# A change to a kernel

A Trainium2 kernel in raw Bass. Each change is traced through the code before it is run; then its result is given, and at the end why.

## The inputs

From the reference program:

~~~python
kernel_name = 'mk_gps_d1_gnn_r8_9a4c16'
~~~

The reference program's inputs, by name, type and shape:

~~~text
x: float32 [6250, 256]
src: int32 [106250]
dst: int32 [106250]
L0_gnn_Wq: float32 [256, 256]
L0_gnn_bq: float32 [256]
L0_gnn_Wk: float32 [256, 256]
L0_gnn_bk: float32 [256]
L0_gnn_Wv: float32 [256, 256]
L0_gnn_bv: float32 [256]
L0_gnn_Wo: float32 [256, 256]
L0_gnn_bo: float32 [256]
L0_mix_Wqkv: float32 [256, 768]
L0_mix_Wproj: float32 [256, 256]
L0_mix_bproj: float32 [256]
L0_mix_ln_g: float32 [256]
L0_mix_ln_b: float32 [256]
L0_mix_Wg1: float32 [256, 64]
L0_mix_bg1: float32 [64]
L0_mix_Wg2: float32 [64, 256]
L0_mix_bg2: float32 [256]
L0_ffn_Wg: float32 [256, 8]
L0_ffn_bg: float32 [8]
L0_ffn_W1: float32 [8, 256, 512]
L0_ffn_b1: float32 [8, 512]
L0_ffn_W2: float32 [8, 512, 256]
L0_ffn_b2: float32 [8, 256]
~~~

## The kernel

This version passes the check below. Parts that the changes do not touch are left out, as marked.

~~~python
from contextlib import ExitStack, contextmanager
import concourse.bass as bass
from concourse import mybir
F32 = mybir.dt.float32
BF16 = mybir.dt.bfloat16
I32 = mybir.dt.int32
U32 = mybir.dt.uint32
ALU = mybir.AluOpType
ACT = mybir.ActivationFunctionType
AX = mybir.AxisListType.X
P = 128
N = 6250
# ... lines 13 to 16 left out
KC = C // P
NT = (N + P - 1) // P
TPG = 4
GN = TPG * P
NG = (NT + TPG - 1) // TPG
# ... lines 22 to 75 left out
def build(nc, A, out):
    ctx = ExitStack()
    with ctx:
# ... lines 79 to 84 left out
        W = dict(
# ... lines 86 to 89 left out
            x2=dram("x2_d", [NPAD, C], F32), xl=dram("x2_normed", [NPAD, C], F32),
# ... lines 91 to 94 left out
        ident = sbp("ident", [P, P], F32)
        S = {}
        s_const = sem("const_loaded")
        with nc.Block() as block:
            @block.sync
            def _(sp):
                sp.dma_start(ident[:, :], A["ident"]).then_inc(s_const, 16)
                sp.wait_ge(s_const, 16)
        ctxbd = sbp("ctxbd", [P, KC, C], F32)
# ... lines 104 to 109 left out
        with ExitStack() as qx:
            q3 = qx.enter_context(nc.sbuf_tensor("q_parts", [P, NTP, 3, C], BF16))
            with stage(nc) as sem:
                node_tables(nc, A, W, sem, ident, q3, kmax)
            with stage(nc) as sem:
                mix_context(nc, A, W, sem, ident, kmax, ctxbd)
            with ExitStack() as bx:
# ... lines 117 to 120 left out
                with stage(nc) as sem:
                    histogram(nc, A, W, sem, ident, rc, lo, hi, pos_base)
                with stage(nc) as sem:
                    sort_edges(nc, A, W, sem, ident, rc, lo, hi, pos_base)
            with stage(nc) as sem:
                load_sorted(nc, A, W, sem, ident, rowf, rowl, coli, tmap)
            with stage(nc) as sem:
                edge_scores(nc, A, W, sem, rowl, coli, tmap, q3, score)
        with stage(nc) as sem:
            softmax_edges(nc, A, W, sem, ident, rowf, score)
        first = sbp("first_expert", [P, NTP, NEXP], F32)
        second = sbp("second_expert", [P, NTP, NEXP], F32)
        with ExitStack() as ax:
# ... lines 134 to 136 left out
            with stage(nc) as sem:
                combine(nc, A, W, sem, ident, ctxbd, acc, first, second)
# ... lines 139 to 143 left out
        with stage(nc) as sem:
            route(nc, A, W, sem, ident, first, second, slot_i, slot_g, emap, weights)
        with stage(nc) as sem:
            experts(nc, A, W, sem, ident, emap, weights)
        with stage(nc) as sem:
            finish(nc, A, W, sem, slot_g, out)
def node_tables(nc, A, W, sem, ident, q3, kmax):
    with ExitStack() as cx:
# ... lines 152 to 182 left out
        pA = ps("pA", [P, 2 * C])
        pB = ps("pB", [P, 2 * C])
# ... lines 185 to 218 left out
        with nc.Block() as block:
# ... lines 220 to 269 left out
            def _(v):
# ... lines 271 to 310 left out
                def evacuate(i, j, first=False):
# ... lines 312 to 318 left out
                    v.tensor_tensor(qf[:, j, :], pA[:, 0:C], bq[:, :], ALU.add).then_inc(q_done, 1)
                    v.tensor_scalar(kvm[:, j, 0:C], pA[:, C:2 * C], vmask[:, bass.ds(TPG * i + j, 1)], None,
                                    ALU.add).then_inc(km_done, 1)
                    v.wait_ge(proj_b, TPG * i + j + 1)
                    v.tensor_tensor(kv[:, j, :], pB[:, :], bkv[:, :], ALU.add).then_inc(kv_done, 1)
# ... lines 324 to 363 left out
            def _(a):
# ... lines 365 to 370 left out
                def xn_copy(n, x):
                    a.wait_ge(xn_turned, n + 1)
                    a.copy(xnT[:, x, :, :], pT[:, :, :]).then_inc(xnT_done, 1)
# ... lines 374 to 378 left out
                def linear_v(i, j, first=False):
# ... lines 380 to 382 left out
                    a.copy(kvm[:, j, C:2 * C], pC[:, :]).then_inc(vm_read, 1)
                def middle_of_q(i):
                    a.wait_ge(q_rest, i + 1)
                    a.copy(q3[:, bass.ds(TPG * i, TPG), 1, :], qr[:, :, :]).then_inc(q_mid, 1)
                def group(i, x, first=False, last=False):
# ... lines 388 to 401 left out
                    a.copy(q3[:, bass.ds(TPG * i, TPG), 0, :], qf[:, :, :]).then_inc(q_high, 1)
# ... lines 403 to 418 left out
            def _(pe):
                def turn(dst, src, seen):
                    for j in range(TPG):
                        for k in range(KC):
                            t = pe.transpose(dst[:, k, j * P:(j + 1) * P], src[:, j, k * P:(k + 1) * P], ident[:, :])
                    t.then_inc(seen, 1)
                def project(i, x, j, first=False):
                    parts = ((pA, 0, 2 * C, proj_a, (q_done, km_done)), (pB, 2 * C, 4 * C, proj_b, (kv_done,)),
# ... lines 427 to 459 left out
def mix_context(nc, A, W, sem, ident, kmax, ctxbd):
    with ExitStack() as cx:
# ... lines 462 to 490 left out
        with nc.Block() as block:
# ... lines 492 to 510 left out
            def _(v):
# ... lines 512 to 514 left out
                for k in range(KC):
                    v.tensor_scalar(diag[:, k * P:(k + 1) * P], ident[:, :], kcol[:, k:k + 1], None,
# ... lines 517 to 532 left out
                for k in range(KC):
                    v.scalar_tensor_tensor(out=ctxbd[:, k, :], in0=pctx[:, k, 0:C], scalar=rsum[:, k:k + 1],
# ... lines 535 to 545 left out
            def _(pe):
                for k in range(KC):
                    t = pe.transpose(pk[:, k * P:(k + 1) * P], kmax[:, k * P:(k + 1) * P], ident[:, :])
# ... lines 549 to 572 left out
def histogram(nc, A, W, sem, ident, rc, lo, hi, pos_base):
# ... lines 574 to 718 left out
def sort_edges(nc, A, W, sem, ident, rc, lo, hi, pos_base):
    with ExitStack() as cx:
# ... lines 721 to 731 left out
        before = sb("before", [EL, SB_, EL], BF16)
# ... lines 733 to 758 left out
        with nc.Block() as block:
# ... lines 760 to 766 left out
            def _(v):
# ... lines 768 to 791 left out
                v.tensor_copy(idb[:, :], ident[:, :]).then_inc(idb_done, 1)
# ... lines 793 to 802 left out
            def _(a):
                def turned_copy(i):
                    a.wait_ge(turned, i + 1)
                    a.copy(oht[:, :, :], pt[:, 0:SB_, 0:EL]).then_inc(oht_done, 1)
                turned_copy(0)
                with a.Fori(0, NB) as i:
                    for s in range(SB_):
                        a.wait_ge(step, i * SB_ + s + 1)
                        a.copy(seen[:, s, :], pseen[:, 0:NT]).then_inc(snap, 1)
                        if s == 0:
                            a.copy(ohtf[:, :, :], pt[:, 0:SB_, 0:EL]).then_inc(ohtf_done, 1)
# ... lines 814 to 827 left out
            def _(pe):
# ... lines 829 to 857 left out
                pe.matmul(pseen[:, 0:NT], ident[:, :], pos_base[:, :], start=True, stop=False,
# ... lines 859 to 868 left out
def load_sorted(nc, A, W, sem, ident, rowf, rowl, coli, tmap):
    LP = ST // 8
    with ExitStack() as cx:
# ... lines 872 to 891 left out
        with nc.Block() as block:
# ... lines 893 to 917 left out
            def _(pe):
                pe.wait_ge(lf_done, 2)
                for k, dst in ((0, pr), (1, pc)):
                    for c in range(8):
                        t = pe.transpose(dst[:, c, 0:LP], lf[:, k, c, :], ident[0:LP, 0:LP])
                t.then_inc(turned, 1)
def edge_scores(nc, A, W, sem, rowl, coli, tmap, q3, score):
    with ExitStack() as cx:
# ... lines 926 to 949 left out
        with nc.Block() as block:
            @block.sync
            def _(sp):
                sp.dma_start(iota[:, :], A["iota"]).then_inc(c_in, 16)
                sp.dma_start(idf[:, :], A["ident"]).then_inc(c_in, 16)
# ... lines 955 to 997 left out
            def _(a):
                with a.Fori(0, NHB // 2) as i:
                    for x in range(2):
                        a.wait_ge(turned, 2 * i + x + 1)
                        a.copy(oht[:, x, :, :], pt[:, x, 0:HB * P].rearrange("p (s n) -> p s n", s=HB)).then_inc(oht_done, 1)
# ... lines 1003 to 1032 left out
def softmax_edges(nc, A, W, sem, ident, rowf, score):
    L = GPC * P
    G = 5
    with ExitStack() as cx:
# ... lines 1037 to 1042 left out
        cut = sb("cut", [P, L + 1])
# ... lines 1044 to 1080 left out
        with nc.Block() as block:
# ... lines 1082 to 1162 left out
            def _(a):
                with a.Fori(0, GPC // G) as i:
                    a.wait_ge(turned, i + 1)
                    a.copy(st_s[:, :, :, :], s_view[:, bass.ds(i * G, G), :, :]).then_inc(s_staged, 1)
                    a.wait_ge(turned, i + 2)
                    a.copy(sT[:, bass.ds(i * G * P, G * P)].rearrange("p (g e) -> p g e", g=G),
# ... lines 1169 to 1172 left out
                a.copy(st_s[:, :, :, :].rearrange("p g c h -> p g (c h)"),
                       fwd[:, 0:G * P].rearrange("p (g e) -> p g e", g=G)).then_inc(staged2, 1)
                with a.Fori(0, GPC // G - 1) as i:
                    a.wait_ge(turned2, i + 1)
                    a.copy(st_s[:, :, :, :].rearrange("p g c h -> p g (c h)"),
                           fwd[:, bass.ds((i + 1) * G * P, G * P)].rearrange("p (g e) -> p g e", g=G)).then_inc(staged2, 1)
            @block.tensor
            def _(pe):
                with pe.Fori(0, GPC // G) as i:
                    pe.wait_ge(s_staged, i + 1)
                    pe.wait_ge(rows_staged, i + 1)
                    for g in range(G):
                        pe.transpose(p_s[:, g, :], st_s[:, g, :, :].rearrange("p c h -> p (c h)"), ident[:, :])
                        t = pe.transpose(p_r[:, g, :], st_r[:, g, :, :].rearrange("p c h -> p (c h)"), ident[:, :])
# ... lines 1187 to 1189 left out
                with pe.Fori(0, GPC // G) as i:
                    pe.wait_ge(staged2, i + 1)
                    for g in range(G):
                        t = pe.transpose(p_s[:, g, :], st_s[:, g, :, :].rearrange("p c h -> p (c h)"), ident[:, :])
# ... lines 1194 to 1196 left out
def aggregate(nc, A, W, sem, rowl, coli, tmap, score, acc):
    with ExitStack() as cx:
# ... lines 1199 to 1217 left out
        with nc.Block() as block:
# ... lines 1219 to 1232 left out
            def _(a):
                def put(i, x, first=False):
# ... lines 1235 to 1237 left out
                    a.copy(w[:, x, :, C:C + H], score[:, bass.ds(hb * HB, HB), :]).then_inc(p_put, 1)
# ... lines 1239 to 1306 left out
def combine(nc, A, W, sem, ident, ctxbd, acc, first, second):
    with ExitStack() as cx:
# ... lines 1309 to 1328 left out
        qmT = sb("qmT", [P, KC, GN])
# ... lines 1330 to 1343 left out
        xl = sb("xl", [P, TPG, C])
        xlT = sb("xlT", [P, KC, GN])
# ... lines 1346 to 1350 left out
        pA = ps("pA", [P, KC, GN])
        pB = ps("pB", [P, KC, GN])
# ... lines 1353 to 1355 left out
        names = ["w_in", "t_in", "x_in", "bsum_done", "qm_ps", "qm_done", "o_ps", "hg_ps", "hg_done", "g_ps", "g_done", "pr_done",
                 "z_done", "rz_done", "gn_done", "gn_turned", "gnT_done", "y_ps", "xb_done", "x2_done", "stats", "aggr", "var",
                 "std", "rstd", "xl_done", "xl_turned", "xlT_done", "gs_ps", "gs_done", "top_done", "tidx_done", "tif_done",
# ... lines 1359 to 1362 left out
        with nc.Block() as block:
            @block.sync
            def _(sp):
                for dst, n in wnames:
                    full = dst[:, :, :] if len(dst.shape) == 3 else dst[:, :]
                    sp.dma_start(full, A[n]).then_inc(s["w_in"], 16)
                def load_turned(i):
                    sp.dma_start(xnT[:, :, :], W["xnT"][:, :, bass.ds(i * GN, GN)]).then_inc(s["t_in"], 16)
                    sp.dma_start(xmT[:, :, :], W["xmT"][:, :, bass.ds(i * GN, GN)]).then_inc(s["t_in"], 16)
                def load_x(i):
                    sp.dma_start(xg[:, :, :], rows(A["x"], i)).then_inc(s["x_in"], 16)
                def store(i):
                    sp.wait_ge(s["x2_done"], TPG * i + TPG)
                    sp.wait_ge(s["xl_done"], TPG * i + TPG)
                    sp.dma_start(rows(W["x2"], i), x2[:, :, :]).then_inc(s["stored"], 16)
                    sp.dma_start(rows(W["xl"], i), xl[:, :, :]).then_inc(s["stored"], 16)
                def next_inputs(i):
                    sp.wait_ge(s["xb_done"], i + 1)
                    load_x(i + 1)
                load_turned(0)
                load_x(0)
                sp.wait_ge(s["zero_done"], 1)
                for n in range(XFILL):
                    sp.dma_start(W["xs"][n * XROWS:(n + 1) * XROWS, :].rearrange("(p t) c -> p t c", p=P),
                                 zero[:, :, :]).then_inc(s["xs_filled"], 16)
                sp.wait_ge(s["hg_ps"], 1)
                load_turned(1)
                next_inputs(0)
                with sp.Fori(1, NG - 1) as i:
                    sp.wait_ge(s["hg_ps"], i + 1)
                    load_turned(i + 1)
                    store(i - 1)
                    next_inputs(i)
                store(NG - 2)
                store(NG - 1)
                sp.wait_ge(s["stored"], 32 * NG)
                sp.wait_ge(s["xs_filled"], 16 * XFILL)
            @block.vector
            def _(v):
                v.wait_ge(s["w_in"], 16 * len(wnames))
                v.tensor_tensor(bsum[:, :], bo[:, :], bpr[:, :], ALU.add).then_inc(s["bsum_done"], 1)
                v.wait_ge(s["bsum_done"], 1)
                want_stats = counter(v, "x2_stats_want", TPG)
                want_gs = counter(v, "scores_want", 1)
                want_top = counter(v, "top_want", TPG)
                def graph_out(i, first=False):
                    v.tensor_scalar(z[:, :, :], acc[:, bass.ds(i * TPG, TPG), C:C + H], 1e-30, None,
                                    ALU.max).then_inc(s["z_done"], 1)
                    v.wait_ge(s["z_done"], i + 1)
                    if not first:
                        v.wait_ge(s["gn_done"], TPG * i)
                        v.wait_ge(s["gn_turned"], i)
                    v.reciprocal(rz[:, :, :], z[:, :, :]).then_inc(s["rz_done"], 1)
                    v.wait_ge(s["rz_done"], i + 1)
                    for j in range(TPG):
                        v.tensor_tensor(gn[:, j, :].rearrange("p (d h) -> p d h", h=H),
                                        acc[:, bass.ds(i * TPG + j, 1), 0:C].rearrange("p o (d h) -> p (o d) h", h=H),
                                        bc(rz[:, j, :].unsqueeze(1), [P, D, H]), ALU.mult).then_inc(s["gn_done"], 1)
                def gated(i):
                    v.wait_ge(s["o_ps"], i + 1)
                    v.wait_ge(s["g_done"], KC * i + KC)
                    v.tensor_tensor(prT[:, :, :], pB[:, :, :], gT[:, :, :], ALU.mult).then_inc(s["pr_done"], 1)
                def biased_x(i):
                    v.wait_ge(s["x_in"], 16 * i + 16)
                    v.tensor_tensor(xb[:, :, :], xg[:, :, :], bc(bsum[:, :].unsqueeze(1), [P, TPG, C]), ALU.add)\
                     .then_inc(s["xb_done"], 1)
                def sums_and_norm(i, first=False, last=False):
                    if not first:
                        v.wait_ge(s["stored"], 32 * i)
                    v.wait_ge(s["xb_done"], i + 1)
                    v.wait_ge(s["y_ps"], i + 1)
                    for j in range(TPG):
                        v.tensor_tensor(x2[:, j, :], xb[:, j, :], pD[:, j // 2, (j % 2) * C:(j % 2 + 1) * C], ALU.add)\
                         .then_inc(s["x2_done"], 1)
                    for j in range(TPG):
                        v.wait_ge(s["x2_done"], TPG * i + j + 1)
                        v.bn_stats(st[:, j, :], x2[:, j, :]).then_inc(s["stats"], 1)
                    passed(v, s["stats"], want_stats, TPG, TPG * (i + 1) if last else None)
                    for j in range(TPG):
                        v.bn_aggr(mv[:, j, :], st[:, j, :]).then_inc(s["aggr"], 1)
                    v.wait_ge(s["aggr"], TPG * i + TPG)
                    v.tensor_scalar(ve[:, :], mv[:, :, 1], EPS, None, ALU.add).then_inc(s["var"], 1)
                    v.wait_ge(s["std"], i + 1)
                    v.reciprocal(rs[:, :], sd[:, :]).then_inc(s["rstd"], 1)
                    v.wait_ge(s["rstd"], i + 1)
# ... lines 1448 to 1453 stand in the diff
                                    bc(bgt[:, :].unsqueeze(1), [P, TPG, NEXP]), ALU.add).then_inc(s["gs_done"], 1)
                    passed(v, s["gs_done"], want_gs, 1, i + 1 if last else None)
                    for j in range(TPG):
                        v.max(top[:, j, :], gs[:, j, :]).then_inc(s["top_done"], 1)
                    passed(v, s["top_done"], want_top, TPG, TPG * (i + 1) if last else None)
                    for j in range(TPG):
                        v.max_index(tidx[:, j, :], top[:, j, :], gs[:, j, :]).then_inc(s["tidx_done"], 1)
                    v.wait_ge(s["tidx_done"], TPG * i + TPG)
                    v.tensor_copy(tif[:, :, :], tidx[:, :, :]).then_inc(s["tif_done"], 1)
                    v.wait_ge(s["tif_done"], i + 1)
                    sh = [P, TPG, NEXP]
                    for rank, mask, done in ((0, first, "m1_done"), (1, second, "m2_done")):
                        v.tensor_tensor(mask[:, bass.ds(i * TPG, TPG), :], bc(iota[:, :].unsqueeze(1), sh),
                                        bc(tif[:, :, rank:rank + 1], sh), ALU.is_equal).then_inc(s[done], 1)
                    v.wait_ge(s["m1_done"], i + 1)
                    v.wait_ge(s["m2_done"], i + 1)
                graph_out(0, first=True)
                gated(0)
# ... lines 1472 to 1492 stand in the diff
                g.memset(zero[:, :, :], 0.0).then_inc(s["zero_done"], 1)
            @block.scalar
            def _(a):
# ... lines 1496 to 1504 stand in the diff
                    if not first:
                        std(i - 1)
                    a.wait_ge(s["gn_turned"], i + 1)
# ... lines 1508 to 1515 stand in the diff
                a.wait_ge(s["w_in"], 16 * len(wnames))
                group(0, first=True)
# ... lines 1518 to 1531 stand in the diff
                    for j in range(TPG):
                        for k in range(KC):
                            t = pe.matmul(pG[:, j * NEXP:(j + 1) * NEXP], xlT[:, k, j * P:(j + 1) * P], wgt[:, k, :],
                                          start=(k == 0), stop=(k == KC - 1))
                    t.then_inc(s["gs_ps"], 1)
                def group(i, first=False):
                    pe.wait_ge(s["t_in"], 32 * i + 32)
                    for m in range(KC):
                        for k in range(KC):
                            t = pe.matmul(pA[:, m, :], wqm[:, k, m * P:(m + 1) * P], xnT[:, k, :], start=(k == 0), stop=(k == KC - 1))
                    t.then_inc(s["qm_ps"], 1)
                    pe.wait_ge(s["gn_done"], TPG * i + TPG)
                    if not first:
                        pe.wait_ge(s["x2_done"], TPG * i)
                    for j in range(TPG):
                        for k in range(KC):
                            t = pe.transpose(pD[:, k, j * P:(j + 1) * P], gn[:, j, k * P:(k + 1) * P], ident[:, :])
                    t.then_inc(s["gn_turned"], 1)
# ... lines 1550 to 1555 stand in the diff
                        t = pe.matmul(pD[:, m, :], wg2[:, m * P:(m + 1) * P], hgT[:, :], start=True, stop=True)
# ... lines 1557 to 1569 stand in the diff
                    for j in range(TPG):
                        o = pD[:, j // 2, (j % 2) * C:(j % 2 + 1) * C]
                        for k in range(KC):
                            pe.matmul(o, prT[:, k, j * P:(j + 1) * P], wpr[:, k, :], start=(k == 0), stop=False)
                        for k in range(KC):
                            t = pe.matmul(o, gnT[:, k, j * P:(j + 1) * P], wo[:, k, :], start=False, stop=(k == KC - 1))
                    t.then_inc(s["y_ps"], 1)
                pe.wait_ge(s["w_in"], 16 * len(wnames))
                group(0, first=True)
                with pe.Fori(1, NG) as i:
                    group(i)
                turn_xl(NG - 1)
                expert_scores(NG - 1)
def route(nc, A, W, sem, ident, first, second, slot_i, slot_g, emap, weights):
    TE = NT * NEXP
    with ExitStack() as cx:
        def sb(n, s, d=F32):
            return cx.enter_context(nc.sbuf_tensor("r_" + n, s, d))
        def ps(n, s, d=F32):
            return cx.enter_context(nc.psum_tensor("r_" + n, s, d))
        valid = sb("valid", [P, NT])
        dump = sb("dump", [P, 2, NT])
        triu = sb("triu", [P, P])
        jcol = sb("jcol", [P, 1])
        ones = sb("ones", [P, P])
        zero = sb("zero", [P, NT])
        pick = sb("pick", [P, 2, NT, NEXP])
        both = sb("both", [P, NT, NEXP])
        incl = sb("incl", [P, NT, NEXP])
        tot = sb("tot", [P, NT, NEXP])
        t1 = sb("t1", [P, NEXP], I32)
        t2 = sb("t2", [P, NEXP], I32)
        t3 = sb("t3", [P, NEXP], I32)
        tiles = sb("tiles", [P, NEXP])
        tincl = sb("tincl", [P, NEXP])
        base = sb("base", [P, NEXP])
        at0 = sb("at0", [P, NT, NEXP])
        at1 = sb("at1", [P, NT, NEXP])
        at = sb("at", [P, NT, NEXP])
        own = sb("own", [P, 2, NT, NEXP])
        slot = sb("slot", [P, 2, NT])
        slotd = sb("slotd", [P, 2, NT])
        cmp = sb("cmp", [P, NEXP])
        ecol = sb("ecol", [P, 1])
        ecol2 = sb("ecol2", [P, 1])
        ecoli = sb("ecoli", [P, 1], I32)
        xr = sb("xr", [P, 2, RT, C])
        ix = sb("ix", [P, 2, RT, 2], I32)
        pw = ps("pw", [P, TE])
        pt = ps("pt", [P, TE])
        c_in = sem("r_c_in")
        filled = sem("r_filled")
        step = sem("r_step")
        counted = sem("r_counted")
        e_out = sem("r_e_out")
        w_in = sem("r_weights_in")
        x_in = [sem(f"r_x_in{x}") for x in range(2)]
        staged = sem("r_staged")
        landed = [sem(f"r_landed{x}") for x in range(2)]
        NI = NT // RT
        with nc.Block() as block:
            @block.sync
            def _(sp):
                for d, n in ((valid[:, :], "valid"), (dump[:, :, :], "dump"), (triu[:, :], "triu"), (jcol[:, :], "jcol")):
                    sp.dma_start(d, A[n]).then_inc(c_in, 16)
                def load(i, x):
                    sp.dma_start(xr[:, x, :, :], W["xl"][bass.ds(i * RT * P, RT * P), :].rearrange("(j p) c -> p j c", p=P))\
                      .then_inc(x_in[x], 16)
                for x in range(2):
                    load(x, x)
                for d, n in zip(weights, ("w1", "w2", "b1", "b2")):
                    full = d[:, :, :, :] if len(d.shape) == 4 else d[:, :, :]
                    sp.dma_start(full, A[n]).then_inc(w_in, 16)
                sp.wait_ge(step, ROUTE_STEPS)
                sp.dma_start(W["emap"].rearrange("a (p o) -> p (a o)", o=1), ecoli[:, :]).then_inc(e_out, 16)
                sp.wait_ge(e_out, 16)
                sp.dma_start(emap[:, :], W["emap"]).then_inc(e_out, 16)
                for i in range(2, NI):
                    sp.wait_ge(landed[i % 2], 16 * 2 * RT * (i // 2))
                    load(i, i % 2)
# ... lines 1650 to 1717 left out
def experts(nc, A, W, sem, ident, emap, weights):
    with ExitStack() as cx:
# ... lines 1720 to 1733 left out
        py = ps("py", [P, 2, 512])
# ... lines 1735 to 1745 left out
        with nc.Block() as block:
# ... lines 1747 to 1789 left out
            def _(a):
# ... lines 1791 to 1794 left out
                with a.Fori(0, EXT // 2) as i:
                    for x in range(2):
                        a.wait_ge(h_turned, 2 * i + x + 1)
                        a.copy(hT[:, x, :, :], pt[:, x, :, :]).then_inc(hT_done, 1)
                        gelu(2 * i + x + 1, 1 - x)
            @block.tensor
            def _(pe):
                def turn_x(t, r):
                    pe.wait_ge(x_in[r % XR], 16 * (t[0] + r // XR) + 16)
                    for k in range(KC):
                        m = pe.transpose(px[:, r % 2, k * P:(k + 1) * P], x[:, r % XR, k * P:(k + 1) * P], ident[:, :])
# ... lines 1806 to 1812 left out
                def four(i, es):
                    for r in range(XR):
                        t = XR * i + r
                        pe.wait_ge(h_done, t + 1)
                        for c in range(HC):
                            m = pe.transpose(pt[:, r % 2, c, :], h[:, r % 2, c * P:(c + 1) * P], ident[:, :])
# ... lines 1819 to 1911 left out
def kernel(**inputs):
# ... lines 1913 to 1929 left out
    arrays = {
# ... lines 1931 to 1935 left out
        "ident": np.eye(P, dtype=f32), "iota": np.broadcast_to(ar(P, dtype=f32)[None, :], (P, P)).copy(),
# ... lines 1937 to 1943 left out
        "iota8": np.broadcast_to(ar(NEXP, dtype=f32)[None, :], (P, NEXP)).copy(),
        "w1": np.ascontiguousarray(a["L0_ffn_W1"].reshape(NEXP, KC, P, HID).transpose(2, 1, 0, 3)),
        "w2": np.ascontiguousarray(a["L0_ffn_W2"].reshape(NEXP, HC, P, C).transpose(2, 1, 0, 3)),
        "b1": np.broadcast_to(a["L0_ffn_b1"][None], (P, NEXP, HID)).copy(),
        "b2": np.broadcast_to(a["L0_ffn_b2"][None], (P, NEXP, C)).copy(),
        "valid": is_node, "jcol": ar(P, dtype=f32)[:, None].copy(),
# ... lines 1950 to 1958 left out
~~~

## The check

Each version is built for the chip and then run in the instruction-level simulator with its race detector on. The run must end, and the outputs must be finite and agree with the reference within bounds. A version can fail by a data race, a semaphore race, a deadlock, NaN or inf, wrong values, a read of memory that it has not written, or a refusal by the build. The simulator fills memory that was never written with NaN and refuses most reads of bytes that still belong to an earlier tile.

## Change 1, to the kernel above

~~~diff
--- before.py
+++ after.py
@@ -1448,6 +1448,9 @@
                     for j in range(TPG):
                         v.tensor_scalar(xl[:, j, :], x2[:, j, :], mv[:, j, 0:1], rs[:, j:j + 1],
                                         ALU.subtract, ALU.mult).then_inc(s["xl_done"], 1)
+                def xl_copy(i):
+                    v.wait_ge(s["xl_turned"], i + 1)
+                    v.tensor_copy(xlT[:, :, :], pA[:, :, :]).then_inc(s["xlT_done"], 1)
                 def best_two(i, last=False):
                     v.wait_ge(s["gs_ps"], i + 1)
                     v.tensor_tensor(gs[:, :, :], pG[:, 0:TPG * NEXP].rearrange("p (j e) -> p j e", j=TPG),
@@ -1472,21 +1475,25 @@
                 biased_x(0)
                 graph_out(1)
                 sums_and_norm(0, first=True)
+                xl_copy(0)
                 gated(1)
                 biased_x(1)
                 best_two(0)
                 graph_out(2)
                 with v.Fori(2, NG - 1) as i:
                     sums_and_norm(i - 1)
+                    xl_copy(i - 1)
                     gated(i)
                     biased_x(i)
                     best_two(i - 1)
                     graph_out(i + 1)
                 sums_and_norm(NG - 2, last=True)
+                xl_copy(NG - 2)
                 gated(NG - 1)
                 biased_x(NG - 1)
                 best_two(NG - 2, last=True)
                 sums_and_norm(NG - 1, last=True)
+                xl_copy(NG - 1)
                 best_two(NG - 1, last=True)
             @block.gpsimd
             def _(g):
@@ -1496,9 +1503,6 @@
                 def std(i):
                     a.wait_ge(s["var"], i + 1)
                     a.activation(sd[:, :], ve[:, :], ACT.Sqrt).then_inc(s["std"], 1)
-                def xl_copy(i):
-                    a.wait_ge(s["xl_turned"], i + 1)
-                    a.copy(xlT[:, :, :], pB[:, :, :]).then_inc(s["xlT_done"], 1)
                 def group(i, first=False):
                     a.wait_ge(s["qm_ps"], i + 1)
                     a.copy(qmT[:, :, :], pA[:, :, :]).then_inc(s["qm_done"], 1)
@@ -1508,8 +1512,6 @@
                     a.copy(gnT[:, :, :], pD[:, :, :]).then_inc(s["gnT_done"], 1)
                     a.wait_ge(s["hg_ps"], i + 1)
                     a.activation(hgT[:, :], pH[0:GH, :], ACT.Gelu, bias=bg1[:, 0:1]).then_inc(s["hg_done"], 1)
-                    if not first:
-                        xl_copy(i - 1)
                     a.wait_ge(s["g_ps"], i + 1)
                     for k in range(KC):
                         a.activation(gT[:, k, :], pD[:, k, :], ACT.Sigmoid, bias=bg2[:, k:k + 1]).then_inc(s["g_done"], 1)
@@ -1518,14 +1520,13 @@
                 with a.Fori(1, NG) as i:
                     group(i)
                 std(NG - 1)
-                xl_copy(NG - 1)
             @block.tensor
             def _(pe):
                 def turn_xl(i):
                     pe.wait_ge(s["xl_done"], TPG * i + TPG)
                     for j in range(TPG):
                         for k in range(KC):
-                            t = pe.transpose(pB[:, k, j * P:(j + 1) * P], xl[:, j, k * P:(k + 1) * P], ident[:, :])
+                            t = pe.transpose(pA[:, k, j * P:(j + 1) * P], xl[:, j, k * P:(k + 1) * P], ident[:, :])
                     t.then_inc(s["xl_turned"], 1)
                 def expert_scores(i):
                     pe.wait_ge(s["xlT_done"], i + 1)
@@ -1550,6 +1551,11 @@
                     for k in range(KC):
                         t = pe.matmul(pH[0:GH, :], wg1[:, k, :], xmT[:, k, :], start=(k == 0), stop=(k == KC - 1))
                     t.then_inc(s["hg_ps"], 1)
+                    pe.wait_ge(s["qm_done"], i + 1)
+                    for m in range(KC):
+                        for k in range(KC):
+                            t = pe.matmul(pB[:, m, :], ctxbd[:, k, m * P:(m + 1) * P], qmT[:, k, :], start=(k == 0), stop=(k == KC - 1))
+                    t.then_inc(s["o_ps"], 1)
                     pe.wait_ge(s["gnT_done"], i + 1)
                     pe.wait_ge(s["hg_done"], i + 1)
                     for m in range(KC):
@@ -1557,13 +1563,6 @@
                     t.then_inc(s["g_ps"], 1)
                     if not first:
                         turn_xl(i - 1)
-                        pe.wait_ge(s["xlT_done"], i)
-                    pe.wait_ge(s["qm_done"], i + 1)
-                    for m in range(KC):
-                        for k in range(KC):
-                            t = pe.matmul(pB[:, m, :], ctxbd[:, k, m * P:(m + 1) * P], qmT[:, k, :], start=(k == 0), stop=(k == KC - 1))
-                    t.then_inc(s["o_ps"], 1)
-                    if not first:
                         expert_scores(i - 1)
                     pe.wait_ge(s["pr_done"], i + 1)
                     pe.wait_ge(s["g_done"], KC * i + KC)
~~~

### Trace

1. The hunks, in order.
 - Vector helper: new `xl_copy(i)`, which waits `xl_turned` and copies pA to xlT, incrementing `xlT_done`.
 - Vector schedule: `xl_copy(k)` is placed right after every `sums_and_norm(k)`: 0, the loop's i-1, NG-2, NG-1.
 - Scalar: `xl_copy` (it read pB) and its two calls are removed.
 - Tensor `turn_xl`: destination pB becomes pA.
 - Tensor `group`: the `o` matmuls into pB, with their `qm_done` wait, move up between `hg_ps` and the `gnT_done` wait. The `xlT_done` wait before them goes. `expert_scores(i-1)` now follows `turn_xl(i-1)` directly.

2. Sizes and operand legality. NT = (6250+127)//128 = 49 and NG = (49+3)//4 = 13. pA and pB are `[P, KC, GN]` with GN = 512, and `sb`/`ps` elsewhere default to F32, so each k row is one 2 KiB bank. The local definitions of `sb` and `ps` in combine are left out. No buffer is added. `v.tensor_copy(xlT, pA)` has one PSUM input and an SBUF output, legal for VectorE by the Trainium skill's PSUM page. Each transpose writes 128 columns inside one bank, as it did in pB.

3. New tensor order in group(i): qm→pA, gn turned→pD, hg→pH, wait `qm_done` i+1, o→pB, wait `gnT_done` and `hg_done`, g→pD, `turn_xl(i-1)`→pA, `expert_scores(i-1)`→pG, wait `pr_done` and `g_done`, y→pD. The TensorE page states that MATMULs start and complete in program order, so an increment on a later matmul covers earlier ones.

4. pA: can `turn_xl(i-1)` overwrite qm of group i before ScalarE has copied it? The reader is `a.copy(qmT[:, :, :], pA[:, :, :]).then_inc(s["qm_done"], 1)`. For i = 1 the tensor queue passes `pe.wait_ge(s["qm_done"], i + 1)`, value 2, before o, hence before turn_xl(0). At i = 12 the value is 13. After the loop, turn_xl(12) comes after the same 13. Safe.

5. pA in the other direction: can qm of group i+1 land while VectorE copies xl? In group i, `expert_scores(i-1)` holds `xlT_done` at i, the completion of xl_copy(i-1). For group 2 this is `xlT_done` 1, met in group 1. Group 1's qm has no earlier xl write in pA. Scalar and Vector reads of pA cannot collide: VectorE reads after `xl_turned`, which follows `qm_done`, and ScalarE's next read needs a qm issued after `xlT_done`. These two edges close the bank.

6. pB: does removal of the `xlT_done` wait expose it? Its only writer now is o and its reader is gated: `v.tensor_tensor(prT[:, :, :], pB[:, :, :], gT...)` incrementing `pr_done`. Group i ends behind `pr_done` i+1 before group i+1 can write pB. For group 1, `pr_done` 1 was waited in group 0. Ordered.

7. qmT: o reads it earlier than before. ScalarE's next write waits `qm_ps` i+2, raised by matmuls behind o of group i on the in-order queue. The data are there because of `qm_done` i+1. Inputs: sync reloads xnT and xmT after `hg_ps` i+1, and o reads ctxbd and qmT only, so moving o behind `hg_ps` leaves no read of those buffers uncovered.

8. xlT: can VectorE overwrite it under an older score matmul? For xl_copy(1), the old reader is expert_scores(0), whose `gs_ps` 1 was awaited in best_two(0) earlier in the Vector queue. For xl_copy(12), best_two(11) waits `gs_ps` 12 first. The page's same-engine hazard does not arise, since the consumer is TensorE behind `xlT_done`. xl itself: sums_and_norm(i) rewrites it after VectorE passed `xl_turned` i in xl_copy(i-1), raised on the last of the 4*KC transposes.

9. pG: can expert_scores(i-1) overwrite scores still being read by best_two(i-2)? TensorE first needs `xl_done` 4i from sums_and_norm(i-1), and VectorE reaches that only after best_two(i-2), which passes its `gs_done` check before going on. Values at i = 2: best_two(0) then sums_and_norm(1), `xl_done` 8. Ordered. The body of `passed` is left out, but `top` and later waits (`m1_done`, `m2_done`) also lie behind the read of gs, and expert_scores waits for a later Vector completion as well.

10. pD and pH. g needs `gnT_done` and `hg_done` i+1 and y needs `g_done`, both kept. The next gn transpose needs `x2_done` 4(i+1), kept. ScalarE may read g in pD while turn_xl writes pA: separate tensors of whole banks. The next hg write to pH comes after `hg_done` i+1. Nothing here was dropped.

11. Deadlock, first trips. Vector: graph_out(0), then gated(0) needs `o_ps` 1 and `g_done` KC. Tensor group 0 runs qm, turns gn, hg, then needs `qm_done` 1; Scalar's first act is that copy. Then gnT, gelu, g, sigmoid, so gated(0) completes and y follows with `pr_done` 1. Vector: biased_x(0), graph_out(1), sums_and_norm(0), whose `std` 1 needs Scalar group 1's first copy, from `qm_ps` 2. Tensor group 1 supplies that after `t_in` 64, loaded behind `hg_ps` 1. It then has `gn_done` 8 and waits `x2_done` 4, raised before std.

12. Does xl_copy(0), now blocking Vector, withhold anything needed for `xl_turned` 1? Before turn_xl(0) the tensor queue needs `qm_done` 2, `gnT_done` 2, `hg_done` 2 and `xl_done` 4. Scalar supplies the first three after std(0), and Vector has issued the last. None needs gated(1). Then `xlT_done` 1 releases expert_scores(0), and gated(1) finds `o_ps` 2 and, once sigmoid is done, `g_done` 2KC. `pr_done` 2 then releases y.

13. Middle trip i = 6: Vector runs sums_and_norm(5), with `stored` 160 from store(4) in sync's trip 5, whose waits are `hg_ps` 6, `x2_done` 20 and `xl_done` 20, all past. xl_copy(5) waits `xl_turned` 6 from group 6, which needs `gn_done` 28 from graph_out(6) in Vector's previous trip. gated(6), biased_x(6), best_two(5) with `gs_ps` 6, and graph_out(7) follow. No cycle.

14. Tail: group 12 scores node group 11 and ends with `y_ps` 13. Vector does sums_and_norm(12); Scalar's trailing std(12) answers `var` 13. `xl_done` 52 releases turn_xl(12), `xl_turned` 13 releases xl_copy(12), and `xlT_done` 13 releases expert_scores(12), then best_two(12). Thirteen copies, thirteen increments, all from VectorE alone now, so `xlT_done` has a single producer.

15. Values: the copy is fp32 to fp32 of the same shape, and turn_xl and xl_copy agree on pA; o and gated agree on pB. No moved read takes an old trip's data.

16. Weighing: no fault was met. The riskiest access is the new transpose into pA, shared with qm; `pe.wait_ge(s["qm_done"], i + 1)`, now ahead of it, closes one side and `xlT_done` in `expert_scores` the other. The forecast is a pass.

Verdict before the run: it passes the check (chance of passing: 94 in 100).

### Result

The version passed the check.

## Why change 1 passed

A near version deadlocked:

~~~text
DeadlockException: Deadlock detected!
simulate(): machine quiescent with 47 timeline(s) still parked — deadlock:
  core 0 I-5343: parked on SemWait { wait: SyncWait { sync_type: semaphore, id: 123, ant_name: Some("c_gs_ps"), wait_mode: sem_ge_reg, wait_value: None, wait_reg: Some("DVE_DVE___fori_5276_i_snap_5279") }, receive_overhead_ns: 7 }
  core 0 I-5551: parked on SemWait { wait: SyncWait { sync_type: semaphore, id: 243, ant_name: Some("c_qm_ps"), wait_mode: sem_ge_reg, wait_value: None, wait_reg: Some("Activation_tmp_5548") }, receive_overhead_ns: 8 }
[cut]
~~~

From that version to this one:

~~~diff
--- before.py
+++ after.py
@@ -1483,4 +1483,5 @@
                 with v.Fori(2, NG - 1) as i:
                     sums_and_norm(i - 1)
+                    xl_copy(i - 1)
                     gated(i)
                     biased_x(i)
@@ -1488,8 +1489,10 @@
                     graph_out(i + 1)
                 sums_and_norm(NG - 2, last=True)
+                xl_copy(NG - 2)
                 gated(NG - 1)
                 biased_x(NG - 1)
                 best_two(NG - 2, last=True)
                 sums_and_norm(NG - 1, last=True)
+                xl_copy(NG - 1)
                 best_two(NG - 1, last=True)
             @block.gpsimd
~~~

The change could most easily have broken at the handshake for xlT. ScalarE's two `xl_copy` calls are gone, so `xlT_done` now rises only from VectorE. On the tensor queue, `expert_scores(i - 1)` waits `pe.wait_ge(s["xlT_done"], i + 1)` inside the helper before it can raise `gs_ps`. VectorE must therefore issue one copy per node group, ahead of the `best_two` that waits for `gs_ps`. The calls after each `sums_and_norm` do this: 0, the loop's `i - 1`, `NG - 2` and `NG - 1`.

The near version lacks the loop call and both tail calls; only `xl_copy(0)` remains. `xlT_done` then stops at 1. The scores of node group 1 need 2, so TensorE stops in its group 2. In the loop's first trip VectorE still passes `gated(2)`, because `o_ps` is raised before the stop, and then parks in `best_two(1)`. The message names this: a DVE wait on `c_gs_ps`, with a register from the `Fori`. The Activation wait on `c_qm_ps` is likely ScalarE waiting for group 3's projection, which TensorE never issues.

The rule comes from the code: every counted wait needs its producer. Bank sharing is kept by `qm_done` before `turn_xl`, and by `xlT_done` before the next projection.

The trace in hindsight. The forecast was right. Steps 12 to 14 decided it: they find a copy for each score, "Thirteen copies, thirteen increments", recounted as 1 + 10 + 2, the loop running from 2 to 11. Steps 4 to 6 close the shared banks pA and pB. One detail of step 12 is false: ScalarE raises `qm_done` 2 with the copy that stands before std(0) in `group(1)`, as step 11 says, and only `gnT_done` 2 and `hg_done` 2 come after std(0). The step's conclusion holds, since none of the three needs gated(1). Step 9 leans on `passed`, whose body is left out, though the `tif_done`, `m1_done` and `m2_done` waits are printed behind the read of pG. Step 2 leans on the unseen local `sb` and `ps`, and step 10 on the declaration of pD, which is left out. The pass settles the doubts about deadlock and order for the simulator; a run on the chip is not run.

To carry over. When a copy moves to another engine's queue, count its calls against every trip of the consumer's wait, prologue, loop and tail, and check that each call precedes the later wait on that queue that depends on it.
